# A change to a kernel

A Trainium2 kernel in raw Bass. Each change is traced through the code before it is run; then its result is given, and at the end why.

## The inputs

From the reference program:

~~~python
kernel_name = 'mk_macaron_d2_jaxref_r8_5292e3'
~~~

The reference program's inputs, by name, type and shape:

~~~text
L0_attn_x: float32 [2, 512, 512]
L0_attn_norm_w: float32 [512]
L0_attn_in_proj_w: float32 [18560, 512]
L0_attn_conv_w: float32 [10240, 4]
L0_attn_conv_b: float32 [10240]
L0_attn_dt_bias: float32 [128]
L0_attn_A_log: float32 [128]
L0_attn_Dp: float32 [128]
L0_attn_gnorm_w: float32 [8192]
L0_attn_out_proj_w: float32 [512, 8192]
L0_ffn_w1: int32 [5504, 64]
L0_ffn_s1: float32 [11008]
L0_ffn_w2: int32 [5504, 64]
L0_ffn_s2: float32 [11008]
L0_ffn_w3: int32 [5504, 64]
L0_ffn_s3: float32 [11008]
L1_attn_Wq: float32 [512, 512]
L1_attn_Wk: float32 [128, 512]
L1_attn_Wv: float32 [128, 512]
L1_attn_Wo: float32 [512, 512]
L1_ffn_Wq: float32 [64, 512]
L1_ffn_Wr: float32 [48, 64]
L1_ffn_aux_keys: float32 [128, 64]
L1_ffn_aux_values: float32 [128, 512]
L1_ffn_Wvd: float32 [32, 512]
L1_ffn_Wvu: float32 [512, 32]
L1_ffn_Wu1: float32 [128, 512]
L1_ffn_bu1: float32 [128]
L1_ffn_Wu2: float32 [1, 128]
L1_ffn_bu2: float32 [1]
L1_ffn_gate_w1: float32 []
L1_ffn_gate_bias: float32 []
L1_ffn_log_rel: float32 [128]
~~~

## The kernel

This version passes the check below. Parts that the changes do not touch are left out, as marked.

~~~python
# ... lines 1 to 3 stand in the diff
import concourse.bass as bass
from concourse import mybir
from concourse.alu_op_type import AluOpType as ALU
F32 = mybir.dt.float32
F32R = mybir.dt.float32r
I32 = mybir.dt.int32
ACT = mybir.ActivationFunctionType
AX = mybir.AxisListType
P = 128
SEQS, SEQ, D = 2, 512, 512
TOK = SEQS * SEQ
NT = TOK // P
# ... lines 16 to 19 left out
HEADS, HD, GROUPS, STATE, TAPS, CHUNK = 128, 64, 8, 128, 4, 128
# ... lines 21 to 23 left out
GT = GW // P
# ... lines 25 to 27 left out
class Chip:
# ... lines 29 to 34 left out
    def sb(self, name, shape, dtype=F32):
        return self.ctx.enter_context(self.nc.sbuf_tensor(self.prefix + name, shape, dtype))
# ... lines 37 to 43 left out
        self.hi, self.lo, self.hi_read = hi, lo, hi[:].bitcast(F32)
# ... lines 45 to 48 left out
class Chain:
    def __init__(self, eng, sem, base=0):
        self.eng, self.sem, self.base, self.n = eng, sem, base, 0
    def step(self, ins):
        ins.then_inc(self.sem, 1)
        self.n += 1
    def wait(self):
        self.eng.wait_ge(self.sem, self.base + self.n)
    def link(self, ins):
        self.step(ins)
        self.wait()
def norm_transpose(nc, g, name, dst, xn, rms_w=None, var_out=None):
    x, ps, ident, nhalf = g["x"], g["ps"], g["ident"], g["nhalf"]
    with ExitStack() as ctx:
# ... lines 63 to 66 left out
        rstd = c.sb("rstd", [P, NT])
# ... lines 68 to 165 left out
def q4_ffn(nc, g, name):
    x, ps, d = g["x"], g["ps"], g["dram"]
    with ExitStack() as ctx:
# ... lines 169 to 202 left out
        with nc.Block() as block:
            @block.sync
            def _(e):
                e.dma_start(shifts[:], d["shifts"]).then_inc(sh_in, 16)
                for u in range(NW):
# ... lines 208 to 211 left out
                    rv, sv = view(raw[:, n, :], u), view(scl[:, n, :], u)
# ... lines 213 to 328 left out
    x, ps, d, ident, ones, nhalf = g["x"], g["ps"], g["dram"], g["ident"], g["ones"], g["nhalf"]
# ... lines 330 to 547 left out
def attention(nc, g, name):
    x, ps, psum, d, ident = g["x"], g["ps"], g["psum"], g["dram"], g["ident"]
    QT = SEQ // P
    QPK = NH // NKV
    PAIRS = NH // 2
# ... lines 553 to 557 left out
    HALF = PAIRS // 2
    SCALE = AHD ** -0.5
    with ExitStack() as ctx:
# ... lines 561 to 600 left out
        with nc.Block() as block:
# ... lines 602 to 616 left out
            def _(e):
# ... lines 618 to 624 left out
                with e.Fori(0, SEQS) as b:
# ... lines 626 to 676 left out
                    def turn(m):
                        qt, u = divmod(m, PAIRS)
                        e.wait_ge(exped, b * M + m + 1 + CR)
                        e.wait_ge(pt_act, b * M + m + CR)
                        e.wait_ge(pt_dve, b * M + m + CR)
                        for h in range(2):
                            for t in range(qt + 1):
                                last = e.transpose(psum[:, 4 + h, t * P:(t + 1) * P],
                                                   pr[:, m % 2, h, t * P:(t + 1) * P], ident[:])
                        last.then_inc(turned, 1)
# ... lines 687 to 736 left out
            def _(e):
# ... lines 738 to 747 left out
                with e.Fori(0, SEQS) as b:
# ... lines 749 to 771 left out
                    for m in range(M + 7):
                        if m < M:
# ... lines 774 to 778 left out
                            for h in range(2):
                                hd = 2 * (m % PAIRS) + h
                                last = e.activation(pr[:, m % 2, h, 0:n], psum[:, 2 * (m % 2) + h, 0:n], ACT.Exp,
                                                    bias=nm[:, m % 2, h:h + 1], scale=SCALE,
# ... lines 783 to 798 left out
            def _(e):
# ... lines 800 to 807 left out
                with e.Fori(0, SEQS) as b:
# ... lines 809 to 853 left out
                    for m in range(M + 8):
# ... lines 855 to 862 left out
                        if k is not None and k % 2 == 1:
# ... lines 864 to 866 left out
                            e.tensor_tensor(xv, xv, ps[7], ALU.add).then_inc(x_done, 1)
                    assert ch.n == NC
UNITS = GROUPS * GT
HALF = SEQ // 2
WCOL = HALF + P
# ... lines 872 to 893 stand in the diff
    NRAW, NSPLIT = 4, 4
    with ExitStack() as ctx:
        c_ = Chip(nc, ctx, name)
        hT = c_.pair("hT", [P, DT, TOK])
        ts = c_.sb("ts", [P, NT, 2, HEADS])
        td = c_.sb("td", [P, SEQS * 2, HEADS])
# ... lines 900 to 915 left out
        mask = c_.sb("mask", [P, WCOL])
        cw = c_.sb("cw", [P, GROUPS, 2 + GT, TAPS + 1])
        dgn = c_.sb("dgn", [P, GROUPS, GT, 2])
        hid = c_.sb("hid", [P, 3, SEQS, SEQ])
        bc = c_.sb("bc", [P, 2, SEQS, SEQ])
        gate = c_.sb("gate", [P, 2, SEQS, SEQ])
        z = c_.sb("z", [P, GT, SEQS, SEQ])
        ssq = c_.sb("ssq", [P, SEQS, SEQ])
        zs = c_.pair("zs", [P, 2, SEQ])
        A = c_.sb("A", [P, 2, 2, SEQ])
# ... lines 926 to 958 stand in the diff
            @block.sync
            def _(e):
                def source(kind, n, *rest):
# ... lines 962 to 964 left out
                def load(k):
                    if k >= len(plan.tiles):
                        return
                    if k >= NRAW:
                        e.wait_ge(s["w_lo"], k - NRAW + 1)
                    src = source(*plan.tiles[k])
                    dst = raw[:, k % NRAW, :]
                    if len(src.shape) == 3:
                        dst = dst.rearrange("p (a n) -> p a n", a=DT)
                    e.dma_start(dst, src).then_inc(raw_in[k % NRAW], 16)
                def load_sums(m):
                    if m >= 2 * UNITS:
                        return
                    if m >= 2:
                        e.wait_ge(s["sub_a"] if m % 2 else s["sub_d"], m // 2)
                    ap = bass.AP(tensor=a_dram.tensor, offset=m // 2 * 2 * TOK + m % 2 * SEQ,
                                 ap=[[0, P], [TOK, 2], [1, SEQ]])
                    e.dma_start(A[:, m % 2], ap).then_inc(A_in[m % 2], 16)
                def load_starts(u):
# ... lines 984 to 990 stand in the diff
                        e.dma_start(Eb[HD * h:HD * h + HD, u % 2], ap).then_inc(E_in[u % 2], 16)
                load(0)
                e.dma_start(cw[:], d["conv"].rearrange("g p a k -> p g a k")).then_inc(s["cw_in"], 16)
# ... lines 994 to 1000 left out
                e.dma_start(dgn[:], d["dgn"].rearrange("g p a k -> p g a k")).then_inc(s["const_in"], 16)
                load_starts(0)
                load_starts(1)
                for k in range(4, 8):
                    load(k)
                for item in (("B", 0), ("C", 0), ("h", 0), ("h", 1)):
# ... lines 1007 to 1037 stand in the diff
                        begin(*item)
                        e.wait_ge(s["w_lo"], k + 1)
                    wh, wl = (t[:, k % NSPLIT, :].rearrange("p (a n) -> p a n", a=DT) for t in (w.hi, w.lo))
# ... lines 1041 to 1043 left out
                                       a == 0, a == DT - 1)
                    if b == 1:
                        last.then_inc(s["full"], 1)
                def inner(grp, b):
                    begin("cb", grp, b)
                    if b == 0:
                        e.wait_ge(s["active"], plan.conv["C", grp] + 1)
                    out = banks("cb", grp, b)
                    for c in range(2):
                        q = c * HALF
                        e.matmul(out[:, c, 0:HALF], bc[:, 0, b, q:q + P], bc[:, 1, b, q:q + HALF],
                                 start=True, stop=True)
                        last = e.matmul(out[:, c, HALF:WCOL], bc[:, 0, b, q + P:q + HALF],
                                        bc[:, 1, b, q + P:q + HALF], start=True, stop=True)
                    last.then_inc(s["full"], 1)
                def turn_b(grp):
                    begin("bt", grp)
                    out = banks("bt", grp)[:, 0]
                    for t in range(4):
# ... lines 1063 to 1115 stand in the diff
                    out = banks("sum", grp)[:, 0]
                    for t in range(NT):
                        b, q = divmod(t, 4)
                        last = e.matmul(out[:, t:t + 1], ssq[:, b, q * P:(q + 1) * P], ones[:, 0:1],
                                        start=True, stop=True)
                    last.then_inc(s["full"], 1)
                def out_part(grp, p, i):
                    k, q = plan.tile["o", grp, p, i], part(grp, p, i)
# ... lines 1124 to 1131 stand in the diff
                        sl = (slice(None), q % 2, slice(t * P, (t + 1) * P))
                        last = matmul3(e, ps[4 + t], zs.hi[sl], zs.lo[sl], w.hi[:, k % NSPLIT, :],
                                       w.lo[:, k % NSPLIT, :], i == 0, i == GT - 1)
                    last.then_inc(s["out_used"], 1)
# ... lines 1136 to 1181 stand in the diff
                    return hid[:, n % 3] if kind == "h" else bc[:, 0 if kind == "B" else 1]
                def taps(kind, n):
# ... lines 1184 to 1186 left out
                def split(k):
                    if k >= len(plan.tiles):
                        return
                    e.wait_ge(raw_in[k % NRAW], 16 * (k // NRAW + 1))
                    e.copy(w.hi[:, k % NSPLIT, :], raw[:, k % NRAW, :]).then_inc(s["w_hi"], 1)
# ... lines 1192 to 1198 stand in the diff
                    split(plan.tile[kind, n] + 4)
                def silu(kind, n):
# ... lines 1201 to 1206 stand in the diff
                        e.wait_ge(s["gated"], u - 1)
                        e.wait_ge(s["added"], adds(u - 2))
                    e.activation(gate[:, u % 2], banks("g", u), ACT.Silu).then_inc(free[pair_of("g", u)], 1)
                    split(plan.tile["g", u] + 4)
                def differences(m, blocks):
                    u, b = divmod(m, 2)
                    for c, h, j in blocks:
# ... lines 1214 to 1235 stand in the diff
                        e.wait_ge(*filled("sum", u // GT - 1))
                    dst = ssq[:] if u % GT == 0 else gate[:, u % 2]
                    e.activation(dst, z[:, u % GT], ACT.Square).then_inc(s["squared"], 1)
                def z_part(grp, p, i):
                    q = part(grp, p, i)
                    e.wait_ge(s["gated"], grp * GT + i + 1)
                    if q >= 2:
                        e.wait_ge(s["out_used"], q - 1)
                    e.activation(zs.hi[:, q % 2, :], z[:, i, p, :], ACT.Copy, scale=dgn[:, grp, i, 1:2]
                                 ).then_inc(s["z_hi"], 1)
                def after_part(grp, p, i):
                    e.wait_ge(s["out_used"], part(grp, p, i) + 1)
                    split(plan.tile["o", grp, p, i] + 4)
                for k in range(4):
                    split(k)
# ... lines 1251 to 1310 stand in the diff
                    if k >= len(plan.tiles):
                        return
# ... lines 1313 to 1325 stand in the diff
                    t = z[:, u % GT]
                    e.tensor_tensor(t, t, gate[:, u % 2], ALU.mult).then_inc(s["gated"], 1)
                def add_squares(u):
                    e.wait_ge(s["squared"], u + 1)
                    if u % GT == 0:
                        return
# ... lines 1332 to 1397 stand in the diff
                    e.tensor_tensor(cb[:, b], banks("cb", grp, b)[:, :, 0:WCOL],
                                    mask[:, :].unsqueeze(1).to_broadcast([P, 2, WCOL]), ALU.mult
                                    ).then_inc(free[pair_of("cb", grp, b)], 1)
                def products(m):
                    e.wait_ge(s["exped"], m + 1)
                    if m % (2 * GT) < 2:
                        e.wait_ge(*freed("cb", m // (2 * GT), m % 2))
# ... lines 1405 to 1427 stand in the diff
                    e.scalar_tensor_tensor(zs.lo[:, q % 2, :], z[:, i, p, :], dgn[:, grp, i, 1:2],
                                           zs.hi_read[:, q % 2, :], ALU.mult, ALU.subtract).then_inc(s["z_lo"], 1)
                def means(grp):
                    e.wait_ge(*filled("sum", grp))
                    e.tensor_scalar(sv[:], banks("sum", grp)[:, 0, 0:NT], 1.0 / GW, EPS, ALU.mult, ALU.add
                                    ).then_inc(free[pair_of("sum", grp)], 1)
                def outputs(grp, p):
                    e.wait_ge(s["out_used"], part(grp, p, GT - 1) + 1)
                    e.wait_ge(s["rstd_ready"], grp + 1)
                    for t in range(4):
# ... lines 1438 to 1488 stand in the diff
    w, ws = c_.sb("w", [P, DT, HEADS]), c_.pair("ws", [P, DT, HEADS])
    hp = c_.sb("hp", [P, 2])
    A = c_.sb("A", [P, 1])
# ... lines 1492 to 1494 left out
    w_in, mm, zz_ready, az_ready, ez_ready, w1_ready, ln_ready, a_ready, acs_ready, e_ready, dif, dec_ready, turned, \
        copied, stored, dve, init, w_hi, w_lo = (
# ... lines 1497 to 1500 left out
    with nc.Block() as block:
# ... lines 1502 to 1511 left out
        def _(e):
# ... lines 1513 to 1517 left out
                                   a == DT - 1)
                last.then_inc(mm, 1)
# ... lines 1520 to 1527 stand in the diff
            for t in range(2 * SEQS):
                q = t // 2 * SEQ + t % 2 * P
                last = e.transpose(psum[:, 6, t * P:(t + 1) * P], dec[:, q:q + P], ident[:])
            last.then_inc(turned, 1)
        @block.vector
        def _(e):
# ... lines 1534 to 1558 left out
            for n in range(4):
                e.wait_ge(turned, n + 1)
                src = ps[2 + n].rearrange("p (t h) -> p t h", t=4)
# ... lines 1562 to 1579 left out
def build(nc, d, out, stages):
    ctx = ExitStack()
    with ctx:
        c = Chip(nc, ctx, "s_")
        g = {"dram": d, "x": c.sb("x", [P, NT, D]), "ident": c.sb("ident", [P, P]), "ones": c.sb("ones", [P, P]),
             "nhalf": c.sb("nhalf", [P, 16]),
             "psum": ctx.enter_context(nc.psum_tensor("psum", [P, 8, 512], F32))}
# ... lines 1587 to 1609 left out
def shape_constants():
# ... lines 1611 to 1613 left out
    hi, lo = (0, 4), (28, 28)
# ... lines 1615 to 1700 left out
~~~

## The check

Each version is built for the chip and then run in the instruction-level simulator with its race detector on. The run must end, and the outputs must be finite and agree with the reference within bounds. A version can fail by a data race, a semaphore race, a deadlock, NaN or inf, wrong values, a read of memory that it has not written, or a refusal by the build. The simulator fills memory that was never written with NaN and refuses most reads of bytes that still belong to an earlier tile. The race detector takes semaphore waits and drains, with what follows from them, as order. Queue order serves between TensorE's matmuls and transposes, except in the row-tile case below; on another engine it does not order a compute instruction's write after an earlier compute instruction's read, whatever the distance. It also counts as data races, when nothing orders them, two engines on one PSUM bank and 32-partition quadrant, reads included; two matmuls from different row tiles of one tiling mode into one bank and quadrant; and two Pool instructions in which different Q7 cores both read or both write the same 16 partitions, the cores being counted from each operand's start partition. A wait on an engine's compute instruction covers its earlier compute instructions. Most reads of SBUF or PSUM bytes last written under another tensor's name are refused, padding included.

## Change 1, to the kernel above

~~~diff
--- before.py
+++ after.py
@@ -1,3 +1,4 @@
+import itertools
 import math
 from contextlib import ExitStack
 import numpy as np
@@ -872,22 +873,28 @@
 class Plan:
     def __init__(self):
         tiles = [("B", 0), ("C", 0), ("h", 0), ("h", 1), ("g", 0)]
-        uses = tiles + [("cb", 0, 0), ("cb", 0, 1), ("bt", 0)]
+        uses = tiles + [("t", 0), ("cb", 0, 0), ("cb", 0, 1), ("bt", 0)]
         for u in range(UNITS):
             new = [t for t in (("h", u + 2), ("g", u + 1)) if t[1] < UNITS]
-            tiles, uses = tiles + new, uses + new
+            tiles = tiles + new
+            uses = uses + ([("t", u + 1)] if u + 1 < UNITS else []) + new
             if u % GT == GT - 1:
                 grp = u // GT
-                more = grp + 1 < GROUPS
-                tiles = tiles + ([("B", grp + 1)] if more else []) + [("o", grp, 0, i) for i in range(GT)]
-                tiles = tiles + ([("C", grp + 1)] if more else []) + [("o", grp, 1, i) for i in range(GT)]
-                uses = uses + ([("B", grp + 1)] if more else []) + [("sum", grp)]
-                if more:
-                    uses = uses + [("C", grp + 1), ("cb", grp + 1, 0), ("cb", grp + 1, 1), ("bt", grp + 1)]
+                both = [("B", grp + 1), ("C", grp + 1)] if grp + 1 < GROUPS else []
+                tiles = tiles + both + [("o", grp, p, i) for p in range(SEQS) for i in range(GT)]
+                uses = uses + both + [("sum", grp)]
+                if both:
+                    uses = uses + [("cb", grp + 1, 0), ("cb", grp + 1, 1), ("bt", grp + 1)]
         self.tiles = tiles
         self.tile = {t: n for n, t in enumerate(tiles)}
+        self.uses = uses
         self.use = {t: n for n, t in enumerate(uses)}
         self.conv = {t: n for n, t in enumerate(t for t in tiles if t[0] in "BCh")}
+        self.frees = {}
+        count = [0, 0]
+        for n, t in enumerate(uses):
+            count[n % 2] += t[0] != "t"
+            self.frees[t] = count[n % 2]
 def mamba(nc, g, name):
     x, ps, psum, d, ident, ones, nhalf = (g[n] for n in ("x", "ps", "psum", "dram", "ident", "ones", "nhalf"))
     plan = Plan()
@@ -926,33 +933,37 @@
         L = c_.sb("L", [P, 3, 2, 2, WCOL])
         cb = c_.sb("cb", [P, SEQS, 2, WCOL])
         bt = c_.sb("bt", [P, SEQS, 2, STATE])
-        hc = c_.sb("hc", [P, 2, 4, P])
-        hcw = c_.sb("hcw", [P, 2, 2, P])
+        hc = c_.sb("hc", [P, NT, P])
+        hcw = c_.sb("hcw", [P, 2 * SEQS, P])
         Eb = c_.sb("Eb", [P, 2, SEQS, HALF])
         yo = c_.sb("yo", [P, SEQS, HALF])
-        prev = c_.sb("prev", [STATE, P])
+        prev = c_.sb("prev", [STATE, SEQS, P])
+        zero = c_.sb("zero", [P, 1])
         sv, rstd = c_.sb("sv", [P, NT]), c_.sb("rstd", [P, NT])
-        names = ("const_in", "cw_in", "full", "w_hi", "w_lo", "tapped", "active", "turned", "hc_ready", "hcw_ready", "sub_d",
-                 "sub_a", "exped", "m_ready", "state", "prev_ready", "y_done", "o_done", "combined", "gated",
-                 "squared", "added", "rstd_ready", "z_hi", "z_lo", "out_used", "out_read", "dve")
+        names = ("const_in", "cw_in", "full", "w_hi", "w_lo", "tapped", "active", "hc_ready", "hcw_ready", "sub_d",
+                 "sub_a", "exped", "m_ready", "state", "prev_ready", "y_done", "o_done", "skipped", "yo_ready",
+                 "combined", "gated", "squared", "added", "rstd_ready", "z_hi", "z_lo", "out_used", "out_read", "dve")
         s = {n: c_.sem(n) for n in names}
         free = [c_.sem(f"free{i}") for i in range(2)]
         raw_in = [c_.sem(f"raw_in{i}") for i in range(NRAW)]
         A_in = [c_.sem(f"A_in{i}") for i in range(2)]
         E_in = [c_.sem(f"E_in{i}") for i in range(2)]
-        CONST_IN = 16 * 4
+        CONST_IN = 16 * 3 + 1
         def pair_of(*item):
             return plan.use[item] % 2
         def banks(*item):
             n = 2 * pair_of(*item)
             return psum[:, n:n + 2, :]
         def freed(*item):
-            n = plan.use[item]
-            return free[n % 2], n // 2 + 1
+            if item[0] == "t":
+                return s["hc_ready"], item[1] + 1
+            return free[plan.use[item] % 2], plan.frees[item]
         def filled(*item):
             return s["full"], plan.use[item] + 1
         def adds(u):
             return u // GT * (GT - 1) + u % GT
+        def token_tile(b, c, j):
+            return 4 * c + 2 * b + j
         def part(grp, p, i):
             return (grp * 2 + p) * GT + i
         with nc.Block() as block:
@@ -984,7 +995,7 @@
                     if u >= UNITS:
                         return
                     if u >= 2:
-                        e.wait_ge(s["combined"], u - 1)
+                        e.wait_ge(s["yo_ready"], u - 1)
                     for h in range(2):
                         ap = bass.AP(tensor=e_dram.tensor, offset=(2 * u + h) * TOK + HALF,
                                      ap=[[0, HD], [SEQ, SEQS], [1, HALF]])
@@ -1007,31 +1018,31 @@
                     load(plan.tile[item] + 8)
                 load_sums(2)
                 load_sums(3)
+                load_sums(4)
                 for u in range(UNITS):
+                    grp = u // GT
+                    load_starts(u + 2)
+                    load_sums(2 * u + 5)
+                    load_sums(2 * u + 6)
                     if u % GT or u == 0:
                         load(plan.tile["g", u] + 8)
-                    load_sums(2 * u + 4)
                     if u + 2 < UNITS:
                         load(plan.tile["h", u + 2] + 8)
-                    load_sums(2 * u + 5)
-                    load_starts(u + 2)
-                    if u % GT == GT - 1:
-                        grp = u // GT
-                        if u + 1 < UNITS:
-                            load(plan.tile["g", u + 1] + 8)
-                            load(plan.tile["B", grp + 1] + 8)
+                    if u % GT < GT - 1:
+                        continue
+                    if u + 1 < UNITS:
+                        load(plan.tile["g", u + 1] + 8)
+                        load(plan.tile["B", grp + 1] + 8)
+                        load(plan.tile["C", grp + 1] + 8)
+                    for p in range(SEQS):
                         for i in range(GT):
-                            load(plan.tile["o", grp, 0, i] + 8)
-                        if u + 1 < UNITS:
-                            load(plan.tile["C", grp + 1] + 8)
-                        for i in range(GT):
-                            load(plan.tile["o", grp, 1, i] + 8)
+                            load(plan.tile["o", grp, p, i] + 8)
             @block.tensor
             def _(e):
                 def begin(*item):
                     n = plan.use[item]
                     if n >= 2:
-                        e.wait_ge(free[n % 2], n // 2)
+                        e.wait_ge(*freed(*plan.uses[n - 2]))
                 def project(item, b):
                     k = plan.tile[item]
                     if b == 0:
@@ -1063,53 +1074,56 @@
                         b, j = divmod(t, 2)
                         last = e.transpose(out[:, t * P:(t + 1) * P], bc[:, 0, b, j * P:(j + 1) * P], ident[:])
                     last.then_inc(s["full"], 1)
-                def turn(u, b):
-                    m = 2 * u + b
-                    if b == 0:
-                        e.wait_ge(s["active"], plan.conv["h", u] + 1)
-                        if u and u % GT == 0:
+                def turn(u):
+                    begin("t", u)
+                    e.wait_ge(s["active"], plan.conv["h", u] + 1)
+                    out = banks("t", u)
+                    for b in range(SEQS):
+                        for n in range(4):
+                            c, j = divmod(n, 2)
+                            last = e.transpose(out[:, c, (2 * b + j) * P:(2 * b + j + 1) * P],
+                                               hid[:, u % 3, b, n * P:(n + 1) * P], ident[:])
+                    last.then_inc(s["full"], 1)
+                def states(u):
+                    e.wait_ge(s["hcw_ready"], u + 1)
+                    if u % GT == 0:
+                        e.wait_ge(*freed("bt", u // GT))
+                        if u:
                             e.wait_ge(s["out_read"], 8 * (u // GT) - 3)
-                    if m:
-                        e.wait_ge(s["prev_ready"], m)
-                    for t in range(4):
-                        last = e.transpose(psum[:, 4, t * P:(t + 1) * P], hid[:, u % 3, b, t * P:(t + 1) * P],
-                                           ident[:])
-                    last.then_inc(s["turned"], 1)
-                def state(u, b):
-                    m = 2 * u + b
-                    e.wait_ge(s["hcw_ready"], m + 1)
-                    if b == 0 and u % GT == 0:
-                        e.wait_ge(*freed("bt", u // GT))
-                    for j in range(2):
-                        last = e.matmul(psum[:, 4, 0:P], bt[:, b, j, :], hcw[:, m % 2, j, :], start=j == 0, stop=j == 1)
+                    for b in range(SEQS):
+                        for j in range(2):
+                            last = e.matmul(psum[:, 4, b * P:(b + 1) * P], bt[:, b, j, :], hcw[:, 2 * b + j, :],
+                                            start=j == 0, stop=j == 1)
                     last.then_inc(s["state"], 1)
                 def within(u, b):
                     m = 2 * u + b
                     e.wait_ge(s["m_ready"], m + 1)
                     if u:
-                        e.wait_ge(s["combined"], u)
+                        e.wait_ge(s["skipped"], u)
                     if u and u % GT == 0:
                         e.wait_ge(s["out_read"], 8 * (u // GT) - 2 + b)
                     for c in range(2):
                         q = c * HALF
                         for h in range(2):
                             lo = HD * h
-                            e.matmul(psum[lo:lo + HD, 5 + b, q:q + HALF], hc[:, m % 2, 2 * c, lo:lo + HD],
+                            e.matmul(psum[lo:lo + HD, 5 + b, q:q + HALF], hc[:, token_tile(b, c, 0), lo:lo + HD],
                                      L[:, m % 3, c, h, 0:HALF], start=True, stop=False)
                         for h in range(2):
                             lo = HD * h
-                            last = e.matmul(psum[lo:lo + HD, 5 + b, q + P:q + HALF], hc[:, m % 2, 2 * c + 1, lo:lo + HD],
+                            last = e.matmul(psum[lo:lo + HD, 5 + b, q + P:q + HALF],
+                                            hc[:, token_tile(b, c, 1), lo:lo + HD],
                                             L[:, m % 3, c, h, HALF:WCOL], start=False, stop=True)
                     last.then_inc(s["y_done"], 1)
-                def carried(u, b):
-                    m = 2 * u + b
-                    e.wait_ge(s["prev_ready"], m + 1)
+                def carried(u):
+                    e.wait_ge(s["prev_ready"], u + 1)
                     if u:
-                        e.wait_ge(s["combined"], u)
+                        e.wait_ge(s["yo_ready"], u)
                     if u and u % GT == 0:
                         e.wait_ge(s["out_read"], 8 * (u // GT))
-                    e.matmul(psum[:, 7, b * HALF:(b + 1) * HALF], prev[:], bc[:, 1, b, HALF:SEQ],
-                             start=True, stop=True).then_inc(s["o_done"], 1)
+                    for b in range(SEQS):
+                        last = e.matmul(psum[:, 7, b * HALF:(b + 1) * HALF], prev[:, b, :], bc[:, 1, b, HALF:SEQ],
+                                        start=True, stop=True)
+                    last.then_inc(s["o_done"], 1)
                 def sums(grp):
                     begin("sum", grp)
                     e.wait_ge(s["added"], adds(grp * GT + GT - 1))
@@ -1124,8 +1138,8 @@
                     e.wait_ge(s["w_lo"], k + 1)
                     e.wait_ge(s["z_lo"], q + 1)
                     if i == 0 and p == 0:
-                        e.wait_ge(s["combined"], (grp + 1) * GT)
-                        e.wait_ge(s["prev_ready"], 2 * (grp + 1) * GT)
+                        e.wait_ge(s["skipped"], (grp + 1) * GT)
+                        e.wait_ge(s["yo_ready"], (grp + 1) * GT)
                     for t in range(4):
                         if i == 0 and p == 1:
                             e.wait_ge(s["out_read"], 8 * grp + t + 1)
@@ -1136,46 +1150,39 @@
                 for item in (("B", 0), ("C", 0), ("h", 0), ("h", 1), ("g", 0)):
                     project(item, 0)
                     project(item, 1)
+                turn(0)
                 inner(0, 0)
                 inner(0, 1)
                 turn_b(0)
                 for u in range(UNITS):
                     grp = u // GT
-                    turn(u, 0)
-                    if u + 2 < UNITS:
-                        project(("h", u + 2), 0)
-                    state(u, 0)
+                    more = grp + 1 < GROUPS
+                    states(u)
                     within(u, 0)
-                    turn(u, 1)
-                    if u + 2 < UNITS:
-                        project(("h", u + 2), 1)
-                    carried(u, 0)
-                    state(u, 1)
                     within(u, 1)
+                    carried(u)
                     if u + 1 < UNITS:
-                        project(("g", u + 1), 0)
-                    carried(u, 1)
-                    if u + 1 < UNITS:
-                        project(("g", u + 1), 1)
+                        turn(u + 1)
+                    for item in (("h", u + 2), ("g", u + 1)):
+                        if item[1] < UNITS:
+                            project(item, 0)
+                            project(item, 1)
                     if u % GT < GT - 1:
                         continue
-                    if grp + 1 < GROUPS:
-                        project(("B", grp + 1), 0)
-                        project(("B", grp + 1), 1)
+                    if more:
+                        for item in (("B", grp + 1), ("C", grp + 1)):
+                            project(item, 0)
+                            project(item, 1)
                     for i in range(GT):
                         out_part(grp, 0, i)
-                        if i == 5:
+                        if i == 2:
                             sums(grp)
-                    if grp + 1 < GROUPS:
-                        project(("C", grp + 1), 0)
-                        project(("C", grp + 1), 1)
+                    if more:
+                        inner(grp + 1, 0)
+                        inner(grp + 1, 1)
+                        turn_b(grp + 1)
                     for i in range(GT):
                         out_part(grp, 1, i)
-                        if i == 5 and grp + 1 < GROUPS:
-                            inner(grp + 1, 0)
-                            inner(grp + 1, 1)
-                    if grp + 1 < GROUPS:
-                        turn_b(grp + 1)
             @block.scalar
             def _(e):
                 def target(kind, n):
@@ -1192,7 +1199,7 @@
                 def newest_tap(kind, n):
                     e.wait_ge(*filled(kind, n))
                     if kind == "h" and n >= 3:
-                        e.wait_ge(s["combined"], n - 2)
+                        e.wait_ge(s["skipped"], n - 2)
                     grp, i = taps(kind, n)
                     e.activation(target(kind, n), banks(kind, n), ACT.Identity, bias=cw[:, grp, i, TAPS:TAPS + 1],
                                  scale=cw[:, grp, i, TAPS - 1:TAPS]).then_inc(s["tapped"], 1)
@@ -1201,6 +1208,10 @@
                     e.wait_ge(*freed(kind, n))
                     t = target(kind, n)
                     e.activation(t, t, ACT.Silu).then_inc(s["active"], 1)
+                def turned_b(grp):
+                    e.wait_ge(*filled("bt", grp))
+                    e.copy(bt[:].rearrange("p b j n -> p (b j n)"), banks("bt", grp)[:, 0]
+                           ).then_inc(free[pair_of("bt", grp)], 1)
                 def gate_silu(u):
                     e.wait_ge(*filled("g", u))
                     if u >= 2:
@@ -1214,22 +1225,20 @@
                         lo, to = (0, HALF) if j == 0 else (P, HALF)
                         last = e.activation(L[:, m % 3, c, h, (0 if j == 0 else HALF):(HALF if j == 0 else WCOL)],
                                             A[:, m % 2, h, c * HALF + lo:c * HALF + to], ACT.Relu,
-                                            bias=ts[:, 4 * b + 2 * c + j, 1, 2 * u + h:2 * u + h + 1], scale=-1.0)
+                                            bias=ts[:, token_tile(b, c, j), 1, 2 * u + h:2 * u + h + 1], scale=-1.0)
                     return last
-                def first_differences(m):
+                def all_differences(m):
                     e.wait_ge(A_in[m % 2], 16 * (m // 2 + 1))
                     if m >= 3:
                         e.wait_ge(s["y_done"], m - 2)
-                    differences(m, [(0, 0, 0), (0, 0, 1), (0, 1, 0), (0, 1, 1)])
-                def last_differences(m):
-                    differences(m, [(1, 0, 0), (1, 0, 1), (1, 1, 0), (1, 1, 1)]).then_inc(s["sub_a"], 1)
+                    differences(m, itertools.product(range(2), repeat=3)).then_inc(s["sub_a"], 1)
                 def decay(m):
                     e.wait_ge(s["sub_a"] if m % 2 else s["sub_d"], m // 2 + 1)
                     t = L[:, m % 3].rearrange("p c h i -> p (c h i)")
                     e.activation(t, t, ACT.Exp, scale=-1.0 if m % 2 else 1.0).then_inc(s["exped"], 1)
-                def pass_state(m):
-                    e.wait_ge(s["state"], m + 1)
-                    e.copy(prev[:], psum[:, 4, 0:P]).then_inc(s["prev_ready"], 1)
+                def pass_states(u):
+                    e.wait_ge(s["state"], u + 1)
+                    e.copy(prev[:].rearrange("p b n -> p (b n)"), psum[:, 4, 0:SEQS * P]).then_inc(s["prev_ready"], 1)
                 def square(u):
                     e.wait_ge(s["gated"], u + 1)
                     if u % GT == 0 and u:
@@ -1251,60 +1260,50 @@
                 e.wait_ge(s["cw_in"], 16)
                 for item in (("B", 0), ("C", 0), ("h", 0), ("h", 1)):
                     newest_tap(*item)
-                first_differences(1)
-                last_differences(1)
+                for item in (("B", 0), ("C", 0), ("h", 0)):
+                    silu(*item)
+                gate_silu(0)
+                all_differences(1)
                 decay(0)
                 decay(1)
-                for item in (("B", 0), ("C", 0), ("h", 0), ("h", 1)):
-                    silu(*item)
-                gate_silu(0)
-                e.wait_ge(*filled("bt", 0))
-                e.copy(bt[:].rearrange("p b j n -> p (b j n)"), banks("bt", 0)[:, 0]).then_inc(free[pair_of("bt", 0)], 1)
+                turned_b(0)
                 for u in range(UNITS):
                     grp, i = divmod(u, GT)
+                    more = grp + 1 < GROUPS
+                    if u + 1 < UNITS:
+                        silu("h", u + 1)
+                    pass_states(u)
                     if i:
                         gate_silu(u)
-                    pass_state(2 * u)
                     if u + 1 < UNITS:
                         decay(2 * u + 2)
-                        first_differences(2 * u + 3)
-                    if i:
-                        square(u - 1)
+                        all_differences(2 * u + 3)
                     if u + 2 < UNITS:
                         newest_tap("h", u + 2)
-                    pass_state(2 * u + 1)
                     if u + 1 < UNITS:
-                        last_differences(2 * u + 3)
                         decay(2 * u + 3)
-                    if u + 2 < UNITS:
-                        silu("h", u + 2)
+                    square(u)
                     if i < GT - 1:
                         continue
-                    more = grp + 1 < GROUPS
                     if more:
                         gate_silu(u + 1)
                     z_part(grp, 0, 0)
                     z_part(grp, 0, 1)
                     if more:
                         newest_tap("B", grp + 1)
-                    square(u)
+                        newest_tap("C", grp + 1)
+                        silu("B", grp + 1)
                     for i in range(GT):
+                        z_part(grp, (i + 2) // GT, (i + 2) % GT)
                         after_part(grp, 0, i)
-                        z_part(grp, (i + 2) // GT, (i + 2) % GT)
-                        if i == 1 and more:
-                            silu("B", grp + 1)
-                    if more:
-                        newest_tap("C", grp + 1)
-                    for i in range(GT):
-                        after_part(grp, 1, i)
-                        if i + 2 < GT:
-                            z_part(grp, 1, i + 2)
                         if i == 2 and more:
                             silu("C", grp + 1)
                     if more:
-                        e.wait_ge(*filled("bt", grp + 1))
-                        e.copy(bt[:].rearrange("p b j n -> p (b j n)"), banks("bt", grp + 1)[:, 0]
-                               ).then_inc(free[pair_of("bt", grp + 1)], 1)
+                        turned_b(grp + 1)
+                    for i in range(GT):
+                        if i + 2 < GT:
+                            z_part(grp, 1, i + 2)
+                        after_part(grp, 1, i)
             @block.gpsimd
             def _(e):
                 def low(k):
@@ -1313,13 +1312,16 @@
                     e.wait_ge(s["w_hi"], k + 1)
                     e.tensor_tensor(w.lo[:, k % NSPLIT, :], raw[:, k % NRAW, :], w.hi_read[:, k % NSPLIT, :],
                                     ALU.subtract).then_inc(s["w_lo"], 1)
-                def to_end(m):
-                    u, b = divmod(m, 2)
-                    e.wait_ge(s["hc_ready"], m + 1)
-                    e.tensor_tensor(hcw[:, m % 2].rearrange("p j (h n) -> p j h n", h=2),
-                                    hc[:, m % 2, 0:2].rearrange("p j (h n) -> p j h n", h=2),
-                                    td[:, 2 * b:2 * b + 2, 2 * u:2 * u + 2].unsqueeze(3).to_broadcast([P, 2, 2, HD]),
+                def to_end(u):
+                    e.wait_ge(s["hc_ready"], u + 1)
+                    e.tensor_tensor(hcw[:].rearrange("p t (h n) -> p t h n", h=2),
+                                    hc[:, 0:2 * SEQS].rearrange("p t (h n) -> p t h n", h=2),
+                                    td[:, :, 2 * u:2 * u + 2].unsqueeze(3).to_broadcast([P, 2 * SEQS, 2, HD]),
                                     ALU.mult).then_inc(s["hcw_ready"], 1)
+                def add_carried(u):
+                    e.wait_ge(s["yo_ready"], u + 1)
+                    t = z[:, u % GT, :, HALF:]
+                    e.tensor_tensor(t, t, yo[:], ALU.add).then_inc(s["combined"], 1)
                 def gate_product(u):
                     e.wait_ge(s["combined"], u + 1)
                     e.wait_ge(*freed("g", u))
@@ -1332,66 +1334,63 @@
                     if u % GT > 1:
                         e.wait_ge(s["added"], adds(u) - 1)
                     e.tensor_tensor(ssq[:], ssq[:], gate[:, u % 2], ALU.add).then_inc(s["added"], 1)
-                e.memset(mask[:, P:HALF], 1.0).then_inc(s["const_in"], 16)
+                e.memset(mask[:, P:HALF], 1.0).then_inc(s["const_in"], 1)
                 for k in range(8):
                     low(k)
+                to_end(0)
                 for u in range(UNITS):
                     grp, i = divmod(u, GT)
+                    more = grp + 1 < GROUPS
+                    add_carried(u)
+                    if u + 1 < UNITS:
+                        to_end(u + 1)
+                    gate_product(u)
                     if i or u == 0:
                         low(plan.tile["g", u] + 4)
-                    to_end(2 * u)
-                    if i:
-                        gate_product(u - 1)
-                    to_end(2 * u + 1)
                     if u + 2 < UNITS:
                         low(plan.tile["h", u + 2] + 4)
-                    if i:
-                        add_squares(u - 1)
+                    add_squares(u)
                     if i < GT - 1:
                         continue
-                    more = grp + 1 < GROUPS
                     if more:
                         low(plan.tile["g", u + 1] + 4)
-                    gate_product(u)
-                    if more:
                         low(plan.tile["B", grp + 1] + 4)
-                    add_squares(u)
-                    for i in range(GT):
-                        low(plan.tile["o", grp, 0, i] + 4)
-                        if i == 6:
-                            e.wait_ge(*freed("sum", grp))
-                            e.tensor_tensor(rstd[:], sv[:], nhalf[:, 0:NT], ALU.pow).then_inc(s["rstd_ready"], 1)
-                    if more:
                         low(plan.tile["C", grp + 1] + 4)
-                    for i in range(GT):
-                        low(plan.tile["o", grp, 1, i] + 4)
+                    for p in range(SEQS):
+                        for i in range(GT):
+                            low(plan.tile["o", grp, p, i] + 4)
+                            if p == 0 and i == 4:
+                                e.wait_ge(*freed("sum", grp))
+                                e.tensor_tensor(rstd[:], sv[:], nhalf[:, 0:NT], ALU.pow).then_inc(s["rstd_ready"], 1)
             @block.vector
             def _(e):
                 ch = Chain(e, s["dve"])
-                def convolve(kind, n):
+                def convolve(kind, n, which=(1, 2, 3)):
                     t = hid[:, n % 3] if kind == "h" else bc[:, 0 if kind == "B" else 1]
                     grp, i = (n // GT, 2 + n % GT) if kind == "h" else (n, 0 if kind == "B" else 1)
-                    e.wait_ge(s["tapped"], plan.conv[kind, n] + 1)
-                    for k in (1, 2, 3):
+                    if 1 in which:
+                        e.wait_ge(s["tapped"], plan.conv[kind, n] + 1)
+                    for k in which:
+                        if k > 1:
+                            ch.wait()
                         ins = e.scalar_tensor_tensor(t[:, :, k:], banks(kind, n)[:, :, :SEQ - k],
                                                      cw[:, grp, i, 3 - k:4 - k], t[:, :, k:], ALU.mult, ALU.add)
                         if k < 3:
-                            ch.link(ins)
-                    ins.then_inc(free[pair_of(kind, n)], 1)
+                            ch.step(ins)
+                        else:
+                            ins.then_inc(free[pair_of(kind, n)], 1)
                 def differences(m):
                     u, b = divmod(m, 2)
                     e.wait_ge(A_in[m % 2], 16 * (m // 2 + 1))
                     if m >= 3:
                         e.wait_ge(s["y_done"], m - 2)
-                    for c in range(2):
-                        for h in range(2):
-                            q = c * HALF
-                            t = 4 * b + 2 * c
-                            head = slice(2 * u + h, 2 * u + h + 1)
-                            e.tensor_scalar(L[:, m % 3, c, h, 0:HALF], A[:, m % 2, h, q:q + HALF], ts[:, t, 1, head],
-                                            0.0, ALU.subtract, ALU.min)
-                            last = e.tensor_scalar(L[:, m % 3, c, h, HALF:], A[:, m % 2, h, q + P:q + HALF],
-                                                   ts[:, t + 1, 1, head], 0.0, ALU.subtract, ALU.min)
+                    for c, h, j in itertools.product(range(2), repeat=3):
+                        lo = c * HALF + j * P
+                        hi = (c + 1) * HALF
+                        head = slice(2 * u + h, 2 * u + h + 1)
+                        out = L[:, m % 3, c, h, HALF:WCOL] if j else L[:, m % 3, c, h, 0:HALF]
+                        last = e.scalar_tensor_tensor(out, A[:, m % 2, h, lo:hi], ts[:, token_tile(b, c, j), 1, head],
+                                                      zero[:, 0:1].to_broadcast([P, hi - lo]), ALU.subtract, ALU.min)
                     last.then_inc(s["sub_d"], 1)
                 def masked(grp, b):
                     e.wait_ge(*filled("cb", grp, b))
@@ -1405,23 +1404,24 @@
                     t = L[:, m % 3]
                     e.tensor_tensor(t, t, cb[:, m % 2].unsqueeze(2).to_broadcast([P, 2, 2, WCOL]), ALU.mult
                                     ).then_inc(s["m_ready"], 1)
-                def by_token(m):
-                    u, b = divmod(m, 2)
-                    e.wait_ge(s["turned"], m + 1)
-                    e.tensor_tensor(hc[:, m % 2].rearrange("p t (h n) -> p t h n", h=2),
-                                    ps[4].rearrange("p (t h n) -> p t h n", t=4, h=2),
-                                    ts[:, 4 * b:4 * b + 4, 0, 2 * u:2 * u + 2].unsqueeze(3).to_broadcast([P, 4, 2, HD]),
+                def by_token(u):
+                    e.wait_ge(*filled("t", u))
+                    e.tensor_tensor(hc[:].rearrange("p t (h n) -> p t h n", h=2),
+                                    banks("t", u).rearrange("p c (t h n) -> p (c t) h n", t=4, h=2),
+                                    ts[:, :, 0, 2 * u:2 * u + 2].unsqueeze(3).to_broadcast([P, NT, 2, HD]),
                                     ALU.mult).then_inc(s["hc_ready"], 1)
-                def combine(u):
+                def skip(u):
                     grp, i = divmod(u, GT)
                     e.wait_ge(s["y_done"], 2 * u + 2)
-                    ch.step(e.scalar_tensor_tensor(z[:, i], hid[:, u % 3], dgn[:, grp, i, 0:1], psum[:, 5:7, :],
-                                                   ALU.mult, ALU.add))
+                    e.scalar_tensor_tensor(z[:, i], hid[:, u % 3], dgn[:, grp, i, 0:1], psum[:, 5:7, :],
+                                           ALU.mult, ALU.add).then_inc(s["skipped"], 1)
+                def carried(u):
                     e.wait_ge(E_in[u % 2], 32 * (u // 2 + 1))
-                    e.wait_ge(s["o_done"], 2 * u + 2)
-                    ch.link(e.tensor_tensor(yo[:], ps[7].rearrange("p (b n) -> p b n", b=SEQS), Eb[:, u % 2], ALU.mult))
-                    t = z[:, i, :, HALF:]
-                    e.tensor_tensor(t, t, yo[:], ALU.add).then_inc(s["combined"], 1)
+                    e.wait_ge(s["o_done"], u + 1)
+                    if u:
+                        e.wait_ge(s["combined"], u)
+                    e.tensor_tensor(yo[:], ps[7].rearrange("p (b n) -> p b n", b=SEQS), Eb[:, u % 2], ALU.mult
+                                    ).then_inc(s["yo_ready"], 1)
                 def z_low(grp, p, i):
                     q = part(grp, p, i)
                     e.wait_ge(s["z_hi"], q + 1)
@@ -1438,51 +1438,61 @@
                         n = p * 4 + t
                         e.scalar_tensor_tensor(x[:, n, :], ps[4 + t], rstd[:, n:n + 1], x[:, n, :], ALU.mult, ALU.add
                                                ).then_inc(s["out_read"], 1)
+                ch.link(e.memset(zero[:], 0.0))
                 e.wait_ge(s["cw_in"], 16)
-                e.wait_ge(s["const_in"], CONST_IN)
                 differences(0)
                 for item in (("B", 0), ("C", 0), ("h", 0), ("h", 1)):
                     convolve(*item)
+                differences(2)
+                by_token(0)
+                e.wait_ge(s["const_in"], CONST_IN)
                 masked(0, 0)
+                products(0)
                 masked(0, 1)
-                products(0)
+                products(1)
                 for u in range(UNITS):
                     grp, i = divmod(u, GT)
-                    by_token(2 * u)
+                    more = grp + 1 < GROUPS
+                    skip(u)
+                    carried(u)
                     if u + 1 < UNITS:
-                        differences(2 * u + 2)
-                    products(2 * u + 1)
-                    by_token(2 * u + 1)
+                        by_token(u + 1)
                     if i < GT - 1:
                         products(2 * u + 2)
                     if u + 2 < UNITS:
+                        differences(2 * u + 4)
                         convolve("h", u + 2)
-                    combine(u)
                     if i < GT - 1:
+                        products(2 * u + 3)
                         continue
-                    more = grp + 1 < GROUPS
                     z_low(grp, 0, 0)
                     z_low(grp, 0, 1)
                     if more:
                         convolve("B", grp + 1)
-                    for i in range(2, 6):
+                        convolve("C", grp + 1, (1, 2))
+                    z_low(grp, 0, 2)
+                    if more:
+                        convolve("C", grp + 1, (3,))
+                    z_low(grp, 0, 3)
+                    means(grp)
+                    for i in range(4, GT):
                         z_low(grp, 0, i)
-                    means(grp)
-                    z_low(grp, 0, 6)
-                    z_low(grp, 0, 7)
                     z_low(grp, 1, 0)
                     outputs(grp, 0)
                     z_low(grp, 1, 1)
                     if more:
-                        convolve("C", grp + 1)
-                    for i in range(2, 7):
-                        z_low(grp, 1, i)
+                        masked(grp + 1, 0)
+                    z_low(grp, 1, 2)
                     if more:
-                        masked(grp + 1, 0)
-                    z_low(grp, 1, 7)
+                        products(2 * u + 2)
+                    z_low(grp, 1, 3)
                     if more:
                         masked(grp + 1, 1)
-                        products(2 * u + 2)
+                    z_low(grp, 1, 4)
+                    if more:
+                        products(2 * u + 3)
+                    for i in range(5, GT):
+                        z_low(grp, 1, i)
                     outputs(grp, 1)
 def time_steps(nc, g, c_, hT, ts, td, a_dram, e_dram):
     ps, psum, d, ident = g["ps"], g["psum"], g["dram"], g["ident"]
@@ -1520,8 +1530,9 @@
             e.wait_ge(acs_ready, NTC)
             for n, src in enumerate((dt, acs)):
                 for t in range(NT):
+                    q = t // 2 % 2 * SEQ + t // 4 * HALF + t % 2 * P
                     last = e.transpose(psum[:, 2 + 2 * n + t // 4, (t % 4) * P:(t % 4 + 1) * P],
-                                       src[:, t * P:(t + 1) * P], ident[:])
+                                       src[:, q:q + P], ident[:])
                     if t % 4 == 3:
                         last.then_inc(turned, 1)
             e.wait_ge(dec_ready, 1)
~~~

### Trace

1. Hunks in order.
- Import of `itertools`.
- `Plan`: `("t", u)` becomes a use of the rotating bank pairs 0-1 and 2-3. `C` moves beside `B` in `tiles`. `frees` and `uses` are new. `conv` keeps its formula.
- Buffers: `hc [P,8,P]`, `hcw [P,4,P]`, `prev [.,2,P]`, new `zero`. Semaphores: `turned` goes, `skipped` and `yo_ready` arrive. `CONST_IN` becomes 49.
- Sync: order of the loads, and `load_starts` on `yo_ready`.
- TensorE: `begin` via `freed`; `turn`, `states` and `carried` work per unit; `inner` and `turn_b` of the next group sit between the two output halves.
- ScalarE: `turned_b`, `all_differences`, `pass_states`; `silu("h", u + 1)` replaces `silu("h", u + 2)`, and `silu("h", 1)` leaves the prologue.
- Pool: `to_end` per unit, `add_carried`, memset increment 1, new order.
- VectorE: split `convolve`, `zero` operand, `by_token`, `skip`, `carried`, new order.
- `time_steps`: order of the transposed token tiles.

2. Does TensorE emit the uses in plan order? Plan: B0, C0, h0, h1, g0, t0, cb, cb, bt0, then t(u+1), h(u+2), g(u+1) per unit. At u=7: t8, h9, g8, B1, C1, sum0, cb, cb, bt1. The queue emits `turn(0)`, the two `inner`, `turn_b`, then `turn(u + 1)`, the `h` and `g` projections, B1, C1, `sums(0)` after i=2, `inner`, `inner`, `turn_b`. The orders agree, so `full` counts one per use correctly.

3. Do the pair counts hold with `t` left out? t0 is use 5, and cb(0,1) is use 7. `begin("cb",0,1)` waits `hc_ready >= 1` through `freed`. `frees` skips t in its parity. Each fill waits for the use two before it, so the increments of one `free` semaphore come in plan order even from two engines.

4. Token tiles: `turn` writes column block 2b+j of bank c, and `by_token` flattens it to 4c+2b+j. In `time_steps`, `q = t // 2 % 2 * SEQ + t // 4 * HALF + t % 2 * P` gives t=4c+2b+j the tokens b*512+c*256+j*128. `hc[:, 0:4]` is c=0, index 2b+j, matching `td` and `hcw[:, 2 * b + j]`. The indexing is consistent. The lines that copy `ts` and `td` out of PSUM are partly left out.

5. Is `hc` overwritten early? `by_token(u+1)` waits for the fill of t(u+1), issued after `within(u, *)`. MATMULs complete in program order by the Trainium skill's TensorE page. Pool's read in `to_end(u)` precedes `states(u)` through `hcw_ready`, hence that fill too. `hcw` is covered in the same way, because `to_end(u+1)` waits `hc_ready >= u+2`.

6. Banks 4 to 7. `states(u)` overwrites bank 4 after `carried(u-1)` waited `prev_ready >= u`. At u=8 it waits `out_read >= 5`, the p=1, t=0 read. Its two accumulation groups run one after the other, so the second start cuts off no open sum. `within` waits `skipped >= u`; `carried` waits `yo_ready >= u` and at u=8 `out_read >= 8`. `out_part(0,0,0)` waits `skipped` and `yo_ready` at 8.

7. `const_in`: three DMAs give 48 and the memset gives 1. `CONST_IN = 16 * 3 + 1` is the full total, so no subset meets it. `zero` is written with `ch.link` before `differences(0)`; its stride-zero read has shape [P, hi-lo], matching the output.

8. Middle trip u=3. ScalarE: `silu("h",4)`, `pass_states(3)`, `gate_silu(3)`, `decay(8)`, `all_differences(9)`, which needs `y_done >= 7`. Sync's `load_sums(11)` waits `sub_a >= 5`, which differences 1,3,5,7,9 give. `load_sums(12)` waits `sub_d >= 6`, which `differences(10)` of the same VectorE trip gives. No cycle there.

9. Moved silus: does the value of `active` still match `plan.conv`? `conv` numbers tiles in `tiles` order: B0=0, C0=1, h0=2, h1=3, and h(u+2) is added in trip u, so h8=10 and h9=11 (trip 7). `both` follows: B1=12, C1=13, then h10=14.
ScalarE now issues B0, C0, h0 in the prologue (active 3), and h(u+1) in trip u. After trip 0 it is 4; `turn(1)` needs conv[h1]+1=4, which is right. After `silu("h", 8)` in trip 7 it is 11; `turn(8)` needs 11, right again.

10. Group end, u=7. ScalarE runs `silu("B", 1)` (12) and, in the output loop at i=2, `silu("C", 1)` (13). `silu("h", 9)` comes only in trip 8. The old order had h9 silued in trip 7, before B1, which matched `conv`.
TensorE reaches `inner(1, 0)` after `out_part(0, 0, 7)`: `e.wait_ge(s["active"], plan.conv["C", grp] + 1)` asks for 14. `active` stands at 13.

11. Can the fourteenth increment arrive? The only increment is in `silu`. After the i loop ScalarE calls `turned_b(grp + 1)`, whose first line is `e.wait_ge(*filled("bt", grp + 1))`. That fill is produced by `turn_b(1)`, queued on TensorE behind `inner(1, 0)`. `silu("h", 9)` stands behind `turned_b(1)` in ScalarE's program. So TensorE waits for ScalarE's h9 and ScalarE waits for TensorE's bt1: a closed cycle, independent of timing.

12. Could ScalarE stop earlier? Its `after_part(0,0,i)` waits need `out_used` up to 8. Those parts are issued before `inner(1,0)`; their `z_hi` and `z_lo` come from `z_part` and `z_low`, and part 7's `z_part` is issued at i=5. VectorE goes on until `masked(1, 0)` and stalls there for the cb fill. `means(0)` gets its sum from `sums(0)`, already issued. Everything up to the cycle is reachable.

13. Same miscount elsewhere: `turn(9)` would ask for 12, which B1 already supplies. It lies in trip 8, after the deadlock, and is not reached.

14. Weighing: traced buffers, banks and counts in group 0 show no unordered access. The certain fault is the cycle at the first group boundary, `active` 13 against 14, with `turned_b(1)` holding back h9. The forecast is a deadlock.

Verdict before the run: it deadlocks (chance of passing: 2 in 100).

### Result

The version deadlocked.

~~~text
DeadlockException: Deadlock detected!
simulate(): machine quiescent with 53 timeline(s) still parked — deadlock:
  core 0 I-11931: parked on SemWait { wait: SyncWait { sync_type: semaphore, id: 106, ant_name: Some("mamba1_full"), wait_mode: sem_ge_imm, wait_value: Some(39), wait_reg: None }, receive_overhead_ns: 8 }
  core 0 I-14588: parked on SemWait { wait: SyncWait { sync_type: semaphore, id: 107, ant_name: Some("mamba1_w_hi"), wait_mode: sem_ge_imm, wait_value: Some(36), wait_reg: None }, receive_overhead_ns: 35 }
  core 0 I-15932: parked on SemWait { wait: SyncWait { sync_type: semaphore, id: 106, ant_name: Some("mamba1_full"), wait_mode: sem_ge_imm, wait_value: Some(37), wait_reg: None }, receive_overhead_ns: 7 }
[cut]
~~~

## Trying a fix

Step 11 found this cycle. `mamba1_full` 39 is `turned_b(1)` on ScalarE; 37 is `masked(1, 0)` on VectorE. Both await fills behind `inner(1, 0)`, which asks `active` 14. Issuing h9's silu before B1's restores `conv` order, also for `turn(9)`. The message is cut.

~~~diff
--- before.py
+++ after.py
@@ -1271,5 +1271,5 @@
                     grp, i = divmod(u, GT)
                     more = grp + 1 < GROUPS
-                    if u + 1 < UNITS:
+                    if u + 1 < UNITS and (i or u == 0):
                         silu("h", u + 1)
                     pass_states(u)
@@ -1293,4 +1293,5 @@
                         newest_tap("B", grp + 1)
                         newest_tap("C", grp + 1)
+                        silu("h", u + 2)
                         silu("B", grp + 1)
                     for i in range(GT):
~~~

At each group end `h(u + 2)` is now silued before B and C, so `active` reaches 14 without `turned_b(1)`, and the next trip skips that silu. Its tap and convolution are already issued in the same trip, so the new wait can be met. Counts return to `conv` in every group. The remaining risk is a second fault beyond the first boundary or in left-out lines. Chance of passing: 84 in 100.

The patched version passed the check.

The run confirms that the two `silu` hunks remove the deadlock and finish with correct outputs; the patched version was not run on a chip. It cures the fault and gives up the later place of h9's silu. By the printed code, thresholds for `inner` and `turn` counted in silu order should also do. "Both await fills behind `inner(1, 0)`": `masked(1, 0)` awaits that call's own fill. "At each group end": the last group has no such silu.

## Why change 1 failed

A wait for a partial count of one engine's compute increments must use the order in which the increments are issued. That rule comes from the code: `active` is one count, and `plan.conv` numbers the tiles in `tiles` order. Before the change ScalarE ran `silu("h", u + 2)` in trip `u`, ahead of B and C, so `conv` was the true order. A chip would hang too: the Trainium skill's page "Debugging Trainium Hangs" lists unsatisfiable semaphore waits as a cause.

The trace in hindsight. The forecast was right, and steps 9 to 11 decided it; recounted, their numbers hold. Step 7's three constant DMAs rest partly on left-out lines, as does step 4's copy of `ts` and `td`; a `GT` of 8 comes from a left-out definition, and the waits of the message fit it. Step 13's second miscount, `turn(9)` asking for 12 and met by B1, was not run; the patched version lacks it, since there the twelfth increment is h9's own. Its pass in the simulator agrees with steps 3 to 8.

To carry over. When a change moves the instructions that increment a counted semaphore, recount each wait's threshold from the new issue order, above all at group boundaries where several kinds of tile share the count.
